# A change to a kernel

A Trainium2 kernel in raw Bass. Each change is traced through the code before it is run; then its result is given, and at the end why.

## The inputs

From the reference program:

~~~python
kernel_name = 'mk_hybrid_d1_jaxref_r8_27fb6d'
~~~

The reference program's inputs, by name, type and shape:

~~~text
L0_attn_a_hidden_states: float32 [2, 512, 512]
L0_attn_a_in_proj_w: float32 [18560, 512]
L0_attn_a_conv_w: float32 [10240, 1, 4]
L0_attn_a_conv_b: float32 [10240]
L0_attn_a_dt_bias: float32 [128]
L0_attn_a_A_log: float32 [128]
L0_attn_a_D: float32 [128]
L0_attn_a_norm_w: float32 [8192]
L0_attn_a_out_proj_w: float32 [512, 8192]
L0_attn_b_weight: float32 [512, 512]
L0_attn_b_mask: int32 [512, 512]
L0_ffn_gate_w: float32 [16, 512]
L0_ffn_w_gate_up: float32 [16, 256, 512]
L0_ffn_w_down: float32 [16, 512, 128]
L0_ffn_shared_w_gate_up: float32 [1024, 512]
L0_ffn_shared_w_down: float32 [512, 512]
~~~

## The kernel

This version passes the check below. Parts that the changes do not touch are left out, as marked.

~~~python
import concourse.bass as bass
from concourse import mybir
from contextlib import ExitStack
TOK, HID = 1024, 512
BATCH = 2
SEQ = TOK // BATCH
HEADS, HD, STATE, GROUPS = 128, 64, 128, 8
DIN = HEADS * HD
GW = DIN // GROUPS
GH = HEADS // GROUPS
TAPS = 4
EPS = 1e-5
P = 128
TT = TOK // P
CH = SEQ // P
KT = HID // P
XT = GW // P
CONV = 2 + XT
EXPERTS, SHARED = 16, 4
BLOCKS = EXPERTS + SHARED
def hybrid_layer(nc, x_d, wconv_d, wgate_d, wout_d, wdt_d, cpar_d, gpar_d, dtb_d, alog_d,
                 wsp_d, mask_d, wr_d, wffn_d, out_d, heads_scratch, rows_scratch):
    f32, f32r, bf16 = mybir.dt.float32, mybir.dt.float32r, mybir.dt.bfloat16
    i32, u32 = mybir.dt.int32, mybir.dt.uint32
    ALU = mybir.AluOpType
    ACT = mybir.ActivationFunctionType
    AX = mybir.AxisListType.X
    ctx = ExitStack()
    with ctx:
        def sb(name, shape, dt=f32):
            return ctx.enter_context(nc.sbuf_tensor(name, shape, dt))
        def sem(name):
            return ctx.enter_context(nc.semaphore(name))
        X = sb("X", [P, TT, HID])
        xh = sb("xh", [P, KT, TOK], f32r)
        xl = sb("xl", [P, KT, TOK], f32r)
        NRAW = 4
        raw = sb("raw", [P, NRAW, HID])
        wh = sb("wh", [P, 10, HID], f32r)
        wl = sb("wl", [P, 10, HID], f32r)
        ah = sb("ah", [P, 2, 4, P], f32r)
        al = sb("al", [P, 2, 4, P], f32r)
        cv = sb("cv", [P, 4, SEQ])
        BT = sb("BT", [P, TOK])
        CT = sb("CT", [P, TOK])
        Bt = sb("Bt", [P, TT, P])
        G = sb("G", [P, TT, P])
        Y = sb("Y", [P, TT, GW])
        xs = sb("xs", [P, 2, CH, P])
        xd = sb("xd", [P, CH - 1, P])
        L = sb("L", [P, 4, SEQ])
        S = sb("S", [P, 2, CH - 1, P])
        yo = sb("yo", [P, CH - 1, P])
        gt = sb("gt", [P, 2, HID])
        junk = sb("junk", [P, 2, HID], bf16)
        hp = sb("hp", [P, TT, 5, GH])
        rows = sb("rows", [P, TOK], bf16)
        cpar = sb("cpar", [P, CONV, TAPS + 1])
        gpar = sb("gpar", [P, XT + GH])
        ident = sb("ident", [P, P])
        pick_last = sb("pick_last", [P, P])
# ... lines 62 to 91 left out
        bank = [ctx.enter_context(nc.psum_tensor(f"bank{n}", [P, HID], f32)) for n in range(8)]
        TR, LB, DG, SO = 3, (4, 5), 6, 7
        def b4(n):
            return bank[n][:, :].rearrange("p (a b) -> p a b", a=4)
        Yf = Y[:, :, :].rearrange("p a b -> p (a b)")
        HPW = TT * 5 * GH
# ... lines 98 to 122 left out
        NCONV, NGATE = CONV * BATCH, 2 * TT
        NBIG = NCONV + NGATE + TT
        UNITS = XT * BATCH
        PIECES = CONV + 2 * KT + XT
        per = {}
        def counted(name, n):
            s = sem(name)
            per[name] = (s, n)
            return name
        w_hi = counted("w_hi", PIECES)
        w_lo = counted("w_lo", PIECES - XT)
        wo_lo = counted("wo_lo", XT)
        big_mm = counted("big_mm", NBIG)
        res_ok = counted("res_ok", TT)
        tap0 = counted("tap0", NCONV)
        taps = counted("taps", NCONV * 3)
        conv_th = counted("conv_th", NCONV)
        conv_1p = counted("conv_1p", NCONV)
        conv_ok = counted("conv_ok", NCONV)
        tr_mm = counted("tr_mm", 2 + 2 + UNITS + 2 * TT)
        tr_act = counted("tr_act", 2 + UNITS)
        g_ok = counted("g_ok", 2)
        row_mm = counted("row_mm", 2 * UNITS)
        decay_ok = counted("decay_ok", 2 * UNITS)
        lg_ok = counted("lg_ok", 2 * UNITS)
        xs_ok = counted("xs_ok", UNITS)
        xd_ok = counted("xd_ok", UNITS)
        st_mm = counted("st_mm", UNITS)
        s_step = counted("s_step", 2 * UNITS)
        s_ok = counted("s_ok", UNITS)
        off_mm = counted("off_mm", UNITS)
        off_ok = counted("off_ok", UNITS)
        diag_mm = counted("diag_mm", UNITS)
        ydiag_ok = counted("ydiag_ok", UNITS)
        y_ok = counted("y_ok", UNITS)
        gate_th = counted("gate_th", NGATE)
        gate_ok = counted("gate_ok", NGATE)
        y_gated = counted("y_gated", NGATE)
# ... lines 161 to 168 left out
        cpar_in, gpar_in, hp_in, rows_in = sem("cpar_in"), sem("gpar_in"), sem("hp_in"), sem("rows_in")
        f_hi = counted("f_hi", 6)
        f_lo = counted("f_lo", 6)
# ... lines 172 to 177 left out
        a_lo = counted("a_lo", 4)
# ... lines 179 to 186 left out
        FIT = BLOCKS // 2
        def inc(instr, name, n=1):
            instr.then_inc(per[name][0], n)
        def now(eng, name, i, n):
            eng.wait_ge(per[name][0], per[name][1] * (i + 1) + n)
        def before(eng, name, i, n):
            eng.wait_ge(per[name][0], per[name][1] * i + n)
        def credit(eng, names):
            for name in names:
                eng.sem_inc(per[name][0], per[name][1])
        def phase_end(eng, n):
            eng.drain().then_inc(phase, 1)
            eng.wait_ge(phase, 4 * n)
        W_SLOT = [0, 1, 2, 3, 4, 5, 6, 7, 8, 9, 2, 3, 4, 5, 0, 1, 8, 9, 2, 3, 4, 5, 6, 7, 8, 9]
        W_LAST = ([2 * p + 2 for p in range(CONV)] + [NCONV + TT] * KT + [NCONV + 2 * TT] * KT + [NBIG] * XT)
        W_TICK = [0, 0] + [2 * p - 3 for p in range(2, CONV)] + [16, 16, 17, 18, 20, 21, 22, 23] \
            + [28, 29, 30, 31, 32, 33, 36, 36]
        def earlier(slots, p):
            for q in range(p - 1, -1, -1):
                if slots[q] == slots[p]:
                    return q, False
            for q in range(len(slots) - 1, p - 1, -1):
                if slots[q] == slots[p]:
                    return q, True
        def w_slot_free(eng, i, p):
            q, prev = earlier(W_SLOT, p)
            (before if prev else now)(eng, big_mm, i, W_LAST[q])
        R_SLOT = [p % NRAW for p in range(PIECES)]
        R_COUNT = [R_SLOT.count(n) for n in range(NRAW)]
        def raw_arrived(eng, i, p):
            n = R_SLOT[p]
            eng.wait_ge(raw_in[n], (i * R_COUNT[n] + R_SLOT[:p + 1].count(n)) * 16)
        def piece_split(eng, i, p, wait=now):
            if p < PIECES - XT:
                wait(eng, w_lo, i, p + 1)
            else:
                wait(eng, wo_lo, i, p - (PIECES - XT) + 1)
        def big_bank(k):
            return k % 3
        def big_bank_free(eng, i, k):
            q, wait = (k - 3, now) if k >= 3 else (max(q for q in range(NBIG) if q % 3 == k), before)
            if q < NCONV:
                wait(eng, taps, i, 3 * q + 3)
            elif q < NCONV + NGATE:
                wait(eng, gate_ok, i, q - NCONV + 1)
            else:
                wait(eng, res_ok, i, q - NCONV - NGATE + 1)
        TR_ORDER = ["B0", "B1", "G0", "G1"] + [f"x{u}" for u in range(UNITS)] \
            + [f"y{t}.{m}" for t in range(TT) for m in range(2)]
        def tr_done(eng, i, what):
            now(eng, tr_mm, i, TR_ORDER.index(what) + 1)
        def tr_bank_free(eng, i, what):
            n = TR_ORDER.index(what)
            last, wait = (TR_ORDER[n - 1], now) if n else (TR_ORDER[-1], before)
            if last[0] == "B":
                wait(eng, tr_act, i, int(last[1]) + 1)
            elif last[0] == "G":
                wait(eng, g_ok, i, int(last[1]) + 1)
            elif last[0] == "x":
                wait(eng, tr_act, i, 2 + int(last[1:]) + 1)
            else:
                t, m = map(int, last[1:].split("."))
                wait(eng, y_lo, i, 2 * t + m + 1)
        T_B, T_G, T_X, A_, B_, C_, D_ = 3, 6, 8, 9, 10, 11, 11
        def unit(u):
            return u // 2, u % 2
        NORM_AT = NCONV + NGATE + 2
        def y_evac(k):
            first = NCONV + NGATE
            if k == first - 3:
                return [(0, 0)]
            if k == first - 1:
                return [(0, 1)]
            t = k - first
            return [(t, 0), (t, 1)] if 1 <= t < TT else []
        def conv_unit(k):
            return k // 2, k % 2
        def gate_unit(k):
            return (k - NCONV) // TT, (k - NCONV) % TT
        PH_LN0, PH_PREP, PH_MIXER, PH_LN1, PH_FFN1, PH_LN2, PH_SP, PH_LN3, PH_FFN2 = range(1, 10)
        PREP = dict(scan=21, tokc=29, diff=30, tables=31, cend=30, act=38)
        FFN_ORDER = [("gu", 0, 0), ("gu", 0, 1), ("dn", 0, 0), ("gu", 1, 0), ("dn", 0, 1), ("gu", 1, 1),
                     ("dn", 1, 0), ("dn", 1, 1)]
        DN_LAST = (TT, 2 * TT)
        A_LAST = (4, 8, 12, 16)
        def dn_index(a, t):
            return a * TT + t
        block = ctx.enter_context(nc.Block())
        @block.sync
        def _(sp):
            xv = x_d.rearrange("(t p) h -> p t h", p=P)
            for n in range(4):
                sp.dma_start(X[:, 2 * n:2 * n + 2, :], xv[:, 2 * n:2 * n + 2, :]).then_inc(x_in[n], 16)
            sp.dma_start(raw[:, 3, :], wdt_d).then_inc(dtw_in, 16)
            sp.dma_start(dtb[:, :], dtb_d).then_inc(par_in, 16)
            sp.dma_start(alog[:, :], alog_d).then_inc(par_in, 16)
            sp.dma_start(rraw[:, :, :], wr_d).then_inc(rt_in, 16)
            sp.wait_ge(dve_self, 1)
            with sp.Fori(0, GROUPS) as i:
                before(sp, conv_ok, i, NCONV)
                sp.dma_start(cpar[:, :, :], cpar_d[i]).then_inc(cpar_in, 16)
                before(sp, wo_lo, i, XT)
                before(sp, ydiag_ok, i, UNITS)
                sp.dma_start(gpar[:, :], gpar_d[i]).then_inc(gpar_in, 16)
                for p in range(PIECES):
                    q, prev = earlier(R_SLOT, p)
                    piece_split(sp, i, q, before if prev else now)
                    if p < CONV:
                        src = wconv_d[i, p]
                    elif p < CONV + 2 * KT:
                        src = wgate_d[i, p - CONV]
                    else:
                        src = wout_d[i, p - CONV - 2 * KT]
                    sp.dma_start(raw[:, R_SLOT[p], :], src).then_inc(raw_in[R_SLOT[p]], 16)
            now(sp, w_lo, GROUPS - 1, PIECES - XT)
            now(sp, wo_lo, GROUPS - 1, XT)
            for run in range(2):
                if run == 0:
                    sp.wait_ge(phase, 4 * PH_MIXER)
                    sp.dma_start(wsp, wsp_d.rearrange("k p n -> p k n")).then_inc(sp_in, 16)
                    sp.dma_start(mski, mask_d.rearrange("k p n -> p k n")).then_inc(spm_in, 16)
                with sp.Fori(run * FIT, run * FIT + FIT) as i:
                    for p in range(6):
                        if p < NRAW:
                            before(sp, f_lo, i, {0: 5, 1: 6, 2: 3, 3: 4}[p])
                        else:
                            now(sp, f_lo, i, p - NRAW + 1)
                        sp.dma_start(raw[:, p % NRAW, :], wffn_d[(i - run * FIT) * 6 + p]).then_inc(
                            fraw_in[p % NRAW], 16)
            sp.wait_ge(phase, 4 * PH_FFN2)
            sp.dma_start(out_d.rearrange("(t p) h -> p t h", p=P), X[:, :, :]).then_inc(out_done, 16)
            sp.wait_ge(out_done, 16)
        def fraw_arrived(eng, i, p):
            eng.wait_ge(fraw_in[p % NRAW], 16 * (i * (2 if p % NRAW < 2 else 1) + (2 if p >= NRAW else 1)))
        @block.gpsimd
        def _(pool):
            credit(pool, (w_lo, conv_1p, conv_ok, xd_ok, y_ok, y_gated, f_lo, a_lo))
            steps = [0]
            def step(instr):
                steps[0] += 1
                instr.then_inc(pool_self, 1)
                pool.wait_ge(pool_self, steps[0])
            step(pool.memset(ident[:, :], 0.0))
# ... lines 330 to 353 left out
            step(pool.memset(comb[:, EXPERTS:BLOCKS, :], 0.5))
            pool.sem_inc(const_ok, 1)
            phase_end(pool, PH_LN0)
            phase_end(pool, PH_PREP)
            with pool.Fori(0, GROUPS) as i:
                for k in range(NBIG + 4):
                    for p in range(PIECES - XT):
                        if W_TICK[p] == k:
                            now(pool, w_hi, i, p + 1)
                            inc(pool.tensor_tensor(wl[:, W_SLOT[p], :], raw[:, R_SLOT[p], :],
                                                   wh[:, W_SLOT[p], :], ALU.subtract), w_lo)
                    u = k - (D_ + 1)
                    if 0 <= u < UNITS:
                        pair, b = unit(u)
                        now(pool, ydiag_ok, i, u + 1)
                        now(pool, off_ok, i, u + 1)
                        dst = Y[:, b * CH + 1:(b + 1) * CH, pair * P:(pair + 1) * P]
                        inc(pool.tensor_tensor(dst, dst, yo[:, :, :], ALU.add), y_ok)
                    kc = k - 1
                    if 0 <= kc < NCONV:
                        tile, b = conv_unit(kc)
                        dst = cv[:, kc % 4, :] if tile >= 2 else (BT, CT)[tile][:, b * SEQ:(b + 1) * SEQ]
                        now(pool, conv_th, i, kc + 1)
                        inc(pool.tensor_scalar(gt[:, kc % 2, :], gt[:, kc % 2, :], 1.0, None, ALU.add), conv_1p)
                        now(pool, conv_1p, i, kc + 1)
                        inc(pool.tensor_tensor(dst, dst, gt[:, kc % 2, :], ALU.mult), conv_ok)
                    u = k - (B_ - 1)
                    if 0 <= u < UNITS:
                        pair, b = unit(u)
                        if u == 0:
                            pool.wait_ge(hp_in, 16 * (i + 1))
                        now(pool, xs_ok, i, u + 1)
                        if u:
                            now(pool, st_mm, i, u)
                        else:
                            before(pool, st_mm, i, UNITS)
                        inc(pool.tensor_tensor(
                            xd[:, :, :].rearrange("p c (h d) -> p c h d", d=HD),
                            xs[:, u % 2, 0:CH - 1, :].rearrange("p c (h d) -> p c h d", d=HD),
                            hp[:, b * CH:b * CH + CH - 1, 3, 2 * pair:2 * pair + 2].unsqueeze(3)
                            .to_broadcast([P, CH - 1, 2, HD]), ALU.mult), xd_ok)
                    kg = k - 1
                    if NCONV <= kg < NCONV + NGATE:
                        half, t = gate_unit(kg)
                        n = kg - NCONV
                        now(pool, gate_ok, i, n + 1)
                        now(pool, y_ok, i, UNITS // 2 * (half + 1))
                        dst = Y[:, t, half * HID:(half + 1) * HID]
                        inc(pool.tensor_tensor(dst, dst, gt[:, n % 2, :], ALU.mult), y_gated)
            phase_end(pool, PH_MIXER)
            phase_end(pool, PH_LN1)
# ... lines 405 to 410 left out
                    def w_part(p):
                        now(pool, f_hi, i, p + 1)
                        inc(pool.tensor_tensor(wl[:, p, :], raw[:, p % NRAW, :], wh[:, p, :],
                                               ALU.subtract), f_lo)
                    def a_part(j):
                        now(pool, a_hi, i, j + 1)
                        inc(pool.tensor_tensor(al[:, j % 2, :, :].rearrange("p a b -> p (a b)"),
                                               gt[:, j % 2, :],
                                               ah[:, j % 2, :, :].rearrange("p a b -> p (a b)"),
                                               ALU.subtract), a_lo)
# ... lines 421 to 429 left out
        def _(act):
            credit(act, (w_hi, tap0, conv_th, tr_act, g_ok, decay_ok, gate_th, sq_ok, nrm_sd, y_hi, f_hi, f_th, a_hi))
            steps = [0]
            def step(instr):
                steps[0] += 1
                instr.then_inc(act_step, 1)
                return steps[0]
            def layer_norm(n):
                act.wait_ge(ln_mv, TT * (n + 1))
                nc.scalar.activation(sd8[:, :], mv[:, :, 1], ACT.Sqrt, bias=eps_c[:, 0:1]).then_inc(ln_sd, 1)
                for t in range(TT):
                    act.wait_ge(ln_tr, n * TT + t + 1)
                    nc.scalar.activation(xh[:, :, t * P:(t + 1) * P], b4(t), ACT.Copy).then_inc(ln_hi, 1)
            act.wait_ge(const_ok, 1)
            layer_norm(0)
            act.wait_ge(dtw_in, 16)
            nc.scalar.activation(wh[:, 0, :], raw[:, 3, :], ACT.Copy).then_inc(act_step, 1)
            steps[0] += 1
            act.wait_ge(par_in, 32)
# ... lines 449 to 480 left out
            with act.Fori(0, GROUPS) as i:
                before(act, off_ok, i, UNITS)
                before(act, xd_ok, i, UNITS)
                before(act, decay_ok, i, 2 * UNITS)
                act.dma_start(hp[:, :, :, :].rearrange("p a b c -> p (a b c)"),
                              heads_scratch[i]).then_inc(hp_in, 16)
                before(act, row_mm, i, 2 * UNITS)
                act.dma_start(rows[0:3 * GH, :], rows_scratch[i]).then_inc(rows_in, 16)
                for k in range(NBIG + 4):
                    for p in range(PIECES):
                        if W_TICK[p] == k:
                            raw_arrived(act, i, p)
                            w_slot_free(act, i, p)
                            kt = p - (PIECES - XT)
                            if kt == 0:
                                act.wait_ge(gpar_in, 16 * (i + 1))
                            scale = gpar[:, kt:kt + 1] if kt >= 0 else 1.0
                            inc(nc.scalar.activation(wh[:, W_SLOT[p], :], raw[:, R_SLOT[p], :], ACT.Copy,
                                                     scale=scale), w_hi)
                    if k - T_G in (1, 2):
                        b = k - T_G - 1
                        tr_done(act, i, f"G{b}")
                        if b == 0:
                            before(act, lg_ok, i, 2 * UNITS)
                        inc(nc.scalar.activation(G[:, b * CH:(b + 1) * CH, :], b4(TR), ACT.Copy,
                                                 scale=0.25), g_ok)
                    if k - T_B in (1, 2):
                        b = k - T_B - 1
# ... lines 509 to 514 left out
                    if 0 <= u < UNITS:
                        pair, b = unit(u)
                        tr_done(act, i, f"x{u}")
                        if u == 0:
                            before(act, tr_mm, i, len(TR_ORDER))
                            before(act, sq_ok, i, NGATE)
                        inc(nc.scalar.activation(Y[:, b * CH:(b + 1) * CH, pair * P:(pair + 1) * P], b4(TR),
                                                 ACT.Copy, scale=0.5), tr_act)
                    if k < NCONV:
                        tile, b = conv_unit(k)
                        if k == 0:
                            act.wait_ge(cpar_in, 16 * (i + 1))
                        now(act, big_mm, i, k + 1)
                        if tile >= 2 and k - 4 < 4:
                            before(act, tr_mm, i, TR_ORDER.index(f"x{UNITS - 4 + k - 4}") + 1)
                        elif tile >= 2:
                            tr_done(act, i, f"x{k - 8}")
                        elif tile == 0:
                            before(act, tr_mm, i, 4)
                        else:
                            before(act, off_mm, i, UNITS)
                        dst = cv[:, k % 4, :] if tile >= 2 else (BT, CT)[tile][:, b * SEQ:(b + 1) * SEQ]
                        inc(nc.scalar.activation(dst, bank[big_bank(k)][:, :], ACT.Identity,
                                                 scale=cpar[:, tile, TAPS - 1:TAPS],
                                                 bias=cpar[:, tile, TAPS:TAPS + 1]), tap0)
                    kc = k - 1
                    if 0 <= kc < NCONV:
                        tile, b = conv_unit(kc)
                        src = cv[:, kc % 4, :] if tile >= 2 else (BT, CT)[tile][:, b * SEQ:(b + 1) * SEQ]
                        now(act, taps, i, 3 * kc + 3)
                        if kc >= 2:
                            now(act, conv_ok, i, kc - 1)
                        else:
                            before(act, y_gated, i, NGATE)
                        inc(nc.scalar.activation(gt[:, kc % 2, :], src, ACT.Tanh, scale=0.5), conv_th)
                    u = k - A_
                    if 0 <= u < UNITS:
                        pair, b = unit(u)
                        for h in range(2):
                            n = 2 * u + h
                            if n == 0:
                                act.wait_ge(hp_in, 16 * (i + 1))
                            now(act, row_mm, i, n + 1)
                            if u >= 2:
# ... lines 559 to 561 left out
                            for c in range(CH):
                                last = nc.scalar.activation(
                                    L[:, n % 4, c * P:(c + 1) * P], bank[LB[h]][:, c * P:(c + 1) * P], ACT.Exp,
                                    bias=hp[:, b * CH + c, 0, 2 * pair + h:2 * pair + h + 1])
                            inc(last, decay_ok)
                    if NCONV <= k < NCONV + NGATE:
                        n = k - NCONV
                        now(act, big_mm, i, k + 1)
                        if n >= 2:
                            now(act, y_gated, i, n - 1)
                        else:
                            now(act, conv_ok, i, NCONV)
                        inc(nc.scalar.activation(gt[:, n % 2, :], bank[big_bank(k)][:, :], ACT.Tanh,
                                                 scale=0.5), gate_th)
                    ks = k - 2
                    if NCONV <= ks < NCONV + NGATE:
                        half, t = gate_unit(ks)
                        n = ks - NCONV
                        now(act, y_gated, i, n + 1)
                        if n == 0:
                            before(act, ss_ok, i, 1)
# ... lines 583 to 603 left out
            for run in range(2):
                if run == 0:
                    act.wait_ge(sp_ok, 1)
                    for kt in range(KT):
                        nc.scalar.activation(wh[:, 6 + kt, :], wsp[:, kt, :], ACT.Copy).then_inc(sp_ok, 1)
                else:
                    layer_norm(2)
# ... lines 611 to 617 left out
                    def w_part(p):
                        fraw_arrived(act, i, p)
                        e, kind = divmod(p, 3)
                        if kind < 2:
                            before(act, u_mm, i, 2 * e + 2)
                        else:
                            before(act, dn_mm, i, DN_LAST[e])
                        inc(nc.scalar.activation(wh[:, p, :], raw[:, p % NRAW, :], ACT.Copy), f_hi)
# ... lines 626 to 643 left out
                        w_part(p)
                    for j in range(1, 4):
                        hidden(j)
                phase_end(act, PH_FFN1 if run == 0 else PH_FFN2)
        @block.vector
        def _(dve):
            credit(dve, (wo_lo, taps, lg_ok, xs_ok, s_step, s_ok, off_ok, ydiag_ok, gate_ok,
                         ss_ok, nrm_ok, y_lo, res_ok, f_hg, f_h, dn_acc, c_ok))
            steps = [0]
            def step(instr):
                steps[0] += 1
                instr.then_inc(dve_self, 1)
                dve.wait_ge(dve_self, steps[0])
                return steps[0]
            TS, STT, TTn = nc.vector.tensor_scalar, nc.vector.scalar_tensor_tensor, nc.vector.tensor_tensor
            def layer_norm(n):
                for t in range(TT):
# ... lines 661 to 669 left out
                def lo(t):
                    dve.wait_ge(ln_hi, n * TT + t + 1)
                    TTn(xl[:, :, t * P:(t + 1) * P], b4(t), xh[:, :, t * P:(t + 1) * P],
                        ALU.subtract).then_inc(ln_lo, 1)
                for t in range(TT):
                    if t >= 2:
# ... lines 676 to 726 left out
            step(TS(hp_all[:, :, :, 2, :].rearrange("p g t h -> p (g t) h"),
                    hp_all[:, :, :, 2, :].rearrange("p g t h -> p (g t) h"), 0.5, None, ALU.mult))
            assert steps[0] == PREP["tables"], steps
            phase_end(dve, PH_PREP)
            with dve.Fori(0, GROUPS) as i:
                for k in range(NBIG + 4):
                    for p in range(PIECES - XT, PIECES):
                        if W_TICK[p] == k:
                            kt = p - (PIECES - XT)
                            now(dve, w_hi, i, p + 1)
                            inc(STT(wl[:, W_SLOT[p], :], raw[:, R_SLOT[p], :], gpar[:, kt:kt + 1],
                                    wh[:, W_SLOT[p], :], ALU.mult, ALU.subtract), wo_lo)
                    u = k - B_
                    if 0 <= u < UNITS:
                        pair, b = unit(u)
                        now(dve, st_mm, i, u + 1)
                        if u >= 2:
                            now(dve, off_mm, i, u - 1)
# ... lines 745 to 756 left out
                    if k < NCONV:
                        tile, b = conv_unit(k)
                        dst = cv[:, k % 4, :] if tile >= 2 else (BT, CT)[tile][:, b * SEQ:(b + 1) * SEQ]
                        now(dve, tap0, i, k + 1)
                        for s in range(1, TAPS):
                            if s > 1:
                                now(dve, taps, i, 3 * k + s - 1)
                            last = STT(dst[:, s:SEQ], bank[big_bank(k)][:, 0:SEQ - s],
                                       cpar[:, tile, TAPS - 1 - s:TAPS - s], dst[:, s:SEQ], ALU.mult, ALU.add)
                            inc(last, taps)
                    u = k - (B_ - 1)
                    if 0 <= u < UNITS:
                        pair, b = unit(u)
                        now(dve, tr_act, i, 2 + u + 1)
                        if u == 0:
                            dve.wait_ge(hp_in, 16 * (i + 1))
                        if u >= 2:
                            now(dve, diag_mm, i, u - 1)
                            now(dve, xd_ok, i, u - 1)
                        else:
                            before(dve, diag_mm, i, UNITS - 1 + u)
                            before(dve, xd_ok, i, UNITS - 1 + u)
                        inc(TTn(xs[:, u % 2, :, :].rearrange("p c (h d) -> p c h d", d=HD),
                                Y[:, b * CH:(b + 1) * CH, pair * P:(pair + 1) * P]
                                .rearrange("p c (h d) -> p c h d", d=HD),
                                hp[:, b * CH:(b + 1) * CH, 1, 2 * pair:2 * pair + 2].unsqueeze(3)
                                .to_broadcast([P, CH, 2, HD]), ALU.mult), xs_ok)
                    u = k - C_
                    if 0 <= u < UNITS:
                        pair, b = unit(u)
                        now(dve, off_mm, i, u + 1)
                        if u:
                            now(dve, y_ok, i, u)
                        else:
                            before(dve, y_ok, i, UNITS)
                        so = bank[SO][:, 0:(CH - 1) * P].rearrange("p (c h d) -> p c h d", c=CH - 1, d=HD)
                        inc(TTn(yo[:, :, :].rearrange("p c (h d) -> p c h d", d=HD), so,
                                hp[:, b * CH + 1:(b + 1) * CH, 2, 2 * pair:2 * pair + 2].unsqueeze(3)
                                .to_broadcast([P, CH - 1, 2, HD]), ALU.mult), off_ok)
                        now(dve, diag_mm, i, u + 1)
                        if u == 0:
                            dve.wait_ge(gpar_in, 16 * (i + 1))
                        for h in range(2):
                            hs = slice(pair * P + h * HD, pair * P + (h + 1) * HD)
# ... lines 801 to 840 left out
            for run in range(2):
                if run == 0:
# ... lines 843 to 852 left out
                    TTn(wv, wv, mon[:, :, :].rearrange("p k n -> p (k n)").unsqueeze(2)
                        .to_broadcast([P, KT * HID // 32, 32]), ALU.mult).then_inc(sp_ok, 1)
                    for kt in range(KT):
                        dve.wait_ge(sp_ok, 2 + kt)
# ... lines 857 to 873 left out
                TTn(pr[:, :, :], lg, r8[:, :].unsqueeze(2).to_broadcast([P, TT, EXPERTS]),
                    ALU.subtract).then_inc(rt_dve, 1)
                dve.wait_ge(rt_dve, run * 3 + 3)
                step(nc.vector.tensor_reduce(r8[:, :], pr[:, :, :], axis=AX, op=ALU.add))
# ... lines 878 to 925 left out
        def _(pe):
            mm = nc.tensor.matmul
            credit(pe, (big_mm, tr_mm, row_mm, st_mm, off_mm, diag_mm, out_half, g_mm, u_mm, dn_mm))
            def three(out, hi, lo, w_hi_, w_lo_, first, last, data_left):
                pairs = ((hi, w_hi_), (hi, w_lo_), (lo, w_hi_)) if data_left else \
                    ((w_hi_, hi), (w_hi_, lo), (w_lo_, hi))
                for n, (l, r) in enumerate(pairs):
                    got = mm(out, l, r, start=first and n == 0, stop=last and n == 2)
                return got
            def layer_norm(n):
                for t in range(TT):
                    pe.wait_ge(ln_xn, n * TT + t + 1)
                    for kt in range(KT):
                        last = nc.tensor.transpose(b4(t)[:, kt, :], gt[:, t % 2, kt * P:(kt + 1) * P],
                                                   ident[:, :])
                    last.then_inc(ln_tr, 1)
# ... lines 942 to 961 left out
            with pe.Fori(0, GROUPS) as i:
                def y_transpose(t, m):
                    now(pe, y_gated, i, TT * m + t + 1)
                    tr_bank_free(pe, i, f"y{t}.{m}")
                    for j in range(4):
                        col = m * HID + j * P
                        last = nc.tensor.transpose(b4(TR)[:, j, :], Y[:, t, col:col + P], ident[:, :])
                    inc(last, tr_mm)
                for k in range(NBIG):
# ... lines 971 to 1007 left out
                    if 0 <= u < UNITS:
                        pair, b = unit(u)
                        now(pe, xd_ok, i, u + 1)
                        if u >= 2:
                            now(pe, off_ok, i, u - 1)
                        elif u == 1:
                            now(pe, s_ok, i, 1)
                        else:
                            before(pe, off_ok, i, UNITS)
                            now(pe, tr_act, i, 2)
                        for c in range(CH - 1):
                            last = mm(b4(SO)[:, c, :], Bt[:, b * CH + c, :], xd[:, c, :], start=True, stop=True)
                        inc(last, st_mm)
                    if k - T_B in (0, 1):
                        b = k - T_B
                        now(pe, conv_ok, i, b + 1)
                        tr_bank_free(pe, i, f"B{b}")
                        for c in range(CH):
                            t = b * CH + c
                            last = nc.tensor.transpose(b4(TR)[:, c, :], BT[:, t * P:(t + 1) * P], ident[:, :])
                        inc(last, tr_mm)
                    if k - T_G in (0, 1):
                        b = k - T_G
                        now(pe, conv_ok, i, 2 + b + 1)
                        tr_bank_free(pe, i, f"G{b}")
                        for c in range(CH):
                            t = b * CH + c
                            last = mm(b4(TR)[:, c, :], BT[:, t * P:(t + 1) * P], CT[:, t * P:(t + 1) * P],
                                      start=True, stop=True)
                        inc(last, tr_mm)
                    u = k - T_X
                    if 0 <= u < UNITS:
                        now(pe, conv_ok, i, 4 + u + 1)
                        tr_bank_free(pe, i, f"x{u}")
                        for c in range(CH):
                            last = nc.tensor.transpose(b4(TR)[:, c, :], cv[:, u % 4, c * P:(c + 1) * P],
                                                       ident[:, :])
                        inc(last, tr_mm)
                    u = k - A_
                    if 0 <= u < UNITS:
                        pair, b = unit(u)
                        if u == 0:
                            pe.wait_ge(rows_in, 16 * (i + 1))
# ... lines 1051 to 1061 left out
                    if 0 <= u < UNITS:
# ... lines 1063 to 1073 left out
                        if u:
                            now(pe, ydiag_ok, i, u)
                        else:
                            before(pe, ydiag_ok, i, UNITS)
                        for h in range(2):
                            for c in range(CH):
                                last = mm(b4(DG)[:, c, h * HD:(h + 1) * HD],
                                          L[:, (2 * u + h) % 4, c * P:(c + 1) * P],
                                          xs[:, u % 2, c, h * HD:(h + 1) * HD], start=True, stop=True)
                        inc(last, diag_mm)
                    if k == NCONV + NGATE - 4:
                        y_transpose(0, 0)
                    if k == NCONV + NGATE - 2:
                        y_transpose(0, 1)
            phase_end(pe, PH_MIXER)
            layer_norm(1)
            phase_end(pe, PH_LN1)
            for run in range(2):
                if run == 0:
                    pe.wait_ge(dve_self, PREP["tables"] + 2)
                    mm(bank[7][:, 0:KT * HID // 32], blocks32[:, :], msum[:, :, :].rearrange("p k n -> p (k n)"),
                       start=True, stop=True).then_inc(pe_step, 1)
                    pe.wait_ge(dve_self, PREP["tables"] + 5)
                else:
# ... lines 1098 to 1148 left out
def kernel(**inputs):
# ... lines 1150 to 1153 left out
    def contraction_first(w):
        return w.T.reshape(w.shape[1] // P, P, w.shape[0]).transpose(1, 0, 2)
# ... lines 1156 to 1160 left out
    def by_group(b, c, xx):
        tail = b.shape[1:]
        return np.concatenate([b.reshape(GROUPS, 1, P, *tail), c.reshape(GROUPS, 1, P, *tail),
                               xx.reshape(GROUPS, XT, P, *tail)], axis=1)
# ... lines 1165 to 1174 left out
    gpar = np.concatenate([norm, dres], axis=2)
# ... lines 1176 to 1190 left out
    aps = [nc.dram_tensor(k + "_d", v.shape, mybir.dt.from_np(v.dtype), kind="ExternalInput").ap()
           for k, v in arrays.items()]
    out = nc.dram_tensor("out", (TOK, HID), mybir.dt.float32, kind="ExternalOutput").ap()
    heads = nc.dram_tensor("heads_scratch", (GROUPS, P, TT * 5 * GH), mybir.dt.float32, kind="Internal").ap()
    rows = nc.dram_tensor("rows_scratch", (GROUPS, 3 * GH, TOK), mybir.dt.bfloat16, kind="Internal").ap()
# ... lines 1196 to 1199 left out
~~~

## The check

Each version is built for the chip and then run in the instruction-level simulator with its race detector on. The run must end, and the outputs must be finite and agree with the reference within bounds. A version can fail by a data race, a semaphore race, a deadlock, NaN or inf, wrong values, a read of memory that it has not written, or a refusal by the build. The simulator fills memory that was never written with NaN and refuses most reads of bytes that still belong to an earlier tile. The race detector takes semaphore waits and drains, with what follows from them, as order. Queue order serves between TensorE's matmuls and transposes, except in the row-tile case below; on another engine it does not order a compute instruction's write after an earlier compute instruction's read, whatever the distance. It also counts as data races, when nothing orders them, two engines on one PSUM bank and 32-partition quadrant, reads included; two matmuls from different row tiles of one tiling mode into one bank and quadrant; and two Pool instructions in which different Q7 cores both read or both write the same 16 partitions, the cores being counted from each operand's start partition. A wait on an engine's compute instruction covers its earlier compute instructions. Most reads of SBUF or PSUM bytes last written under another tensor's name are refused, padding included.

## Change 1, to the kernel above

~~~diff
--- before.py
+++ after.py
@@ -46,8 +46,8 @@
         Bt = sb("Bt", [P, TT, P])
         G = sb("G", [P, TT, P])
         Y = sb("Y", [P, TT, GW])
-        xs = sb("xs", [P, 2, CH, P])
-        xd = sb("xd", [P, CH - 1, P])
+        xs = sb("xs", [P, 3, CH, P])
+        xd = sb("xd", [P, 2, CH - 1, P])
         L = sb("L", [P, 4, SEQ])
         S = sb("S", [P, 2, CH - 1, P])
         yo = sb("yo", [P, CH - 1, P])
@@ -137,8 +137,10 @@
         tap0 = counted("tap0", NCONV)
         taps = counted("taps", NCONV * 3)
         conv_th = counted("conv_th", NCONV)
-        conv_1p = counted("conv_1p", NCONV)
-        conv_ok = counted("conv_ok", NCONV)
+        EARLY = 9
+        conv_early = counted("conv_early", EARLY)
+        conv_1p = counted("conv_1p", NCONV - EARLY)
+        conv_late = counted("conv_late", NCONV - EARLY)
         tr_mm = counted("tr_mm", 2 + 2 + UNITS + 2 * TT)
         tr_act = counted("tr_act", 2 + UNITS)
         g_ok = counted("g_ok", 2)
@@ -247,6 +249,11 @@
             else:
                 t, m = map(int, last[1:].split("."))
                 wait(eng, y_lo, i, 2 * t + m + 1)
+        def conv_done(eng, i, n):
+            if n <= EARLY:
+                now(eng, conv_early, i, n)
+            else:
+                now(eng, conv_late, i, n - EARLY)
         T_B, T_G, T_X, A_, B_, C_, D_ = 3, 6, 8, 9, 10, 11, 11
         def unit(u):
             return u // 2, u % 2
@@ -283,7 +290,7 @@
             sp.dma_start(rraw[:, :, :], wr_d).then_inc(rt_in, 16)
             sp.wait_ge(dve_self, 1)
             with sp.Fori(0, GROUPS) as i:
-                before(sp, conv_ok, i, NCONV)
+                before(sp, taps, i, 3 * NCONV)
                 sp.dma_start(cpar[:, :, :], cpar_d[i]).then_inc(cpar_in, 16)
                 before(sp, wo_lo, i, XT)
                 before(sp, ydiag_ok, i, UNITS)
@@ -320,7 +327,7 @@
             eng.wait_ge(fraw_in[p % NRAW], 16 * (i * (2 if p % NRAW < 2 else 1) + (2 if p >= NRAW else 1)))
         @block.gpsimd
         def _(pool):
-            credit(pool, (w_lo, conv_1p, conv_ok, xd_ok, y_ok, y_gated, f_lo, a_lo))
+            credit(pool, (w_lo, conv_1p, conv_late, xd_ok, y_ok, y_gated, f_lo, a_lo))
             steps = [0]
             def step(instr):
                 steps[0] += 1
@@ -357,6 +364,21 @@
             phase_end(pool, PH_PREP)
             with pool.Fori(0, GROUPS) as i:
                 for k in range(NBIG + 4):
+                    u = k - (B_ - 1)
+                    if 0 <= u < UNITS:
+                        pair, b = unit(u)
+                        if u == 0:
+                            pool.wait_ge(hp_in, 16 * (i + 1))
+                        now(pool, xs_ok, i, u + 1)
+                        if u >= 2:
+                            now(pool, st_mm, i, u - 1)
+                        else:
+                            before(pool, st_mm, i, UNITS - 1 + u)
+                        inc(pool.tensor_tensor(
+                            xd[:, u % 2, :, :].rearrange("p c (h d) -> p c h d", d=HD),
+                            xs[:, u % 3, 0:CH - 1, :].rearrange("p c (h d) -> p c h d", d=HD),
+                            hp[:, b * CH:b * CH + CH - 1, 3, 2 * pair:2 * pair + 2].unsqueeze(3)
+                            .to_broadcast([P, CH - 1, 2, HD]), ALU.mult), xd_ok)
                     for p in range(PIECES - XT):
                         if W_TICK[p] == k:
                             now(pool, w_hi, i, p + 1)
@@ -370,28 +392,12 @@
                         dst = Y[:, b * CH + 1:(b + 1) * CH, pair * P:(pair + 1) * P]
                         inc(pool.tensor_tensor(dst, dst, yo[:, :, :], ALU.add), y_ok)
                     kc = k - 1
-                    if 0 <= kc < NCONV:
-                        tile, b = conv_unit(kc)
-                        dst = cv[:, kc % 4, :] if tile >= 2 else (BT, CT)[tile][:, b * SEQ:(b + 1) * SEQ]
+                    if EARLY <= kc < NCONV:
                         now(pool, conv_th, i, kc + 1)
                         inc(pool.tensor_scalar(gt[:, kc % 2, :], gt[:, kc % 2, :], 1.0, None, ALU.add), conv_1p)
-                        now(pool, conv_1p, i, kc + 1)
-                        inc(pool.tensor_tensor(dst, dst, gt[:, kc % 2, :], ALU.mult), conv_ok)
-                    u = k - (B_ - 1)
-                    if 0 <= u < UNITS:
-                        pair, b = unit(u)
-                        if u == 0:
-                            pool.wait_ge(hp_in, 16 * (i + 1))
-                        now(pool, xs_ok, i, u + 1)
-                        if u:
-                            now(pool, st_mm, i, u)
-                        else:
-                            before(pool, st_mm, i, UNITS)
-                        inc(pool.tensor_tensor(
-                            xd[:, :, :].rearrange("p c (h d) -> p c h d", d=HD),
-                            xs[:, u % 2, 0:CH - 1, :].rearrange("p c (h d) -> p c h d", d=HD),
-                            hp[:, b * CH:b * CH + CH - 1, 3, 2 * pair:2 * pair + 2].unsqueeze(3)
-                            .to_broadcast([P, CH - 1, 2, HD]), ALU.mult), xd_ok)
+                        now(pool, conv_1p, i, kc - EARLY + 1)
+                        inc(pool.tensor_tensor(cv[:, kc % 4, :], cv[:, kc % 4, :], gt[:, kc % 2, :],
+                                               ALU.mult), conv_late)
                     kg = k - 1
                     if NCONV <= kg < NCONV + NGATE:
                         half, t = gate_unit(kg)
@@ -487,16 +493,6 @@
                 before(act, row_mm, i, 2 * UNITS)
                 act.dma_start(rows[0:3 * GH, :], rows_scratch[i]).then_inc(rows_in, 16)
                 for k in range(NBIG + 4):
-                    for p in range(PIECES):
-                        if W_TICK[p] == k:
-                            raw_arrived(act, i, p)
-                            w_slot_free(act, i, p)
-                            kt = p - (PIECES - XT)
-                            if kt == 0:
-                                act.wait_ge(gpar_in, 16 * (i + 1))
-                            scale = gpar[:, kt:kt + 1] if kt >= 0 else 1.0
-                            inc(nc.scalar.activation(wh[:, W_SLOT[p], :], raw[:, R_SLOT[p], :], ACT.Copy,
-                                                     scale=scale), w_hi)
                     if k - T_G in (1, 2):
                         b = k - T_G - 1
                         tr_done(act, i, f"G{b}")
@@ -520,6 +516,16 @@
                             before(act, sq_ok, i, NGATE)
                         inc(nc.scalar.activation(Y[:, b * CH:(b + 1) * CH, pair * P:(pair + 1) * P], b4(TR),
                                                  ACT.Copy, scale=0.5), tr_act)
+                    for p in range(PIECES):
+                        if W_TICK[p] == k:
+                            raw_arrived(act, i, p)
+                            w_slot_free(act, i, p)
+                            kt = p - (PIECES - XT)
+                            if kt == 0:
+                                act.wait_ge(gpar_in, 16 * (i + 1))
+                            scale = gpar[:, kt:kt + 1] if kt >= 0 else 1.0
+                            inc(nc.scalar.activation(wh[:, W_SLOT[p], :], raw[:, R_SLOT[p], :], ACT.Copy,
+                                                     scale=scale), w_hi)
                     if k < NCONV:
                         tile, b = conv_unit(k)
                         if k == 0:
@@ -543,7 +549,7 @@
                         src = cv[:, kc % 4, :] if tile >= 2 else (BT, CT)[tile][:, b * SEQ:(b + 1) * SEQ]
                         now(act, taps, i, 3 * kc + 3)
                         if kc >= 2:
-                            now(act, conv_ok, i, kc - 1)
+                            conv_done(act, i, kc - 1)
                         else:
                             before(act, y_gated, i, NGATE)
                         inc(nc.scalar.activation(gt[:, kc % 2, :], src, ACT.Tanh, scale=0.5), conv_th)
@@ -570,7 +576,7 @@
                         if n >= 2:
                             now(act, y_gated, i, n - 1)
                         else:
-                            now(act, conv_ok, i, NCONV)
+                            conv_done(act, i, NCONV)
                         inc(nc.scalar.activation(gt[:, n % 2, :], bank[big_bank(k)][:, :], ACT.Tanh,
                                                  scale=0.5), gate_th)
                     ks = k - 2
@@ -647,7 +653,7 @@
                 phase_end(act, PH_FFN1 if run == 0 else PH_FFN2)
         @block.vector
         def _(dve):
-            credit(dve, (wo_lo, taps, lg_ok, xs_ok, s_step, s_ok, off_ok, ydiag_ok, gate_ok,
+            credit(dve, (wo_lo, taps, conv_early, lg_ok, xs_ok, s_step, s_ok, off_ok, ydiag_ok, gate_ok,
                          ss_ok, nrm_ok, y_lo, res_ok, f_hg, f_h, dn_acc, c_ok))
             steps = [0]
             def step(instr):
@@ -730,6 +736,23 @@
             phase_end(dve, PH_PREP)
             with dve.Fori(0, GROUPS) as i:
                 for k in range(NBIG + 4):
+                    u = k - (B_ - 1)
+                    if 0 <= u < UNITS:
+                        pair, b = unit(u)
+                        now(dve, tr_act, i, 2 + u + 1)
+                        if u == 0:
+                            dve.wait_ge(hp_in, 16 * (i + 1))
+                        if u >= 3:
+                            now(dve, diag_mm, i, u - 2)
+                            now(dve, xd_ok, i, u - 2)
+                        else:
+                            before(dve, diag_mm, i, UNITS)
+                            before(dve, xd_ok, i, UNITS)
+                        inc(TTn(xs[:, u % 3, :, :].rearrange("p c (h d) -> p c h d", d=HD),
+                                Y[:, b * CH:(b + 1) * CH, pair * P:(pair + 1) * P]
+                                .rearrange("p c (h d) -> p c h d", d=HD),
+                                hp[:, b * CH:(b + 1) * CH, 1, 2 * pair:2 * pair + 2].unsqueeze(3)
+                                .to_broadcast([P, CH, 2, HD]), ALU.mult), xs_ok)
                     for p in range(PIECES - XT, PIECES):
                         if W_TICK[p] == k:
                             kt = p - (PIECES - XT)
@@ -764,23 +787,12 @@
                             last = STT(dst[:, s:SEQ], bank[big_bank(k)][:, 0:SEQ - s],
                                        cpar[:, tile, TAPS - 1 - s:TAPS - s], dst[:, s:SEQ], ALU.mult, ALU.add)
                             inc(last, taps)
-                    u = k - (B_ - 1)
-                    if 0 <= u < UNITS:
-                        pair, b = unit(u)
-                        now(dve, tr_act, i, 2 + u + 1)
-                        if u == 0:
-                            dve.wait_ge(hp_in, 16 * (i + 1))
-                        if u >= 2:
-                            now(dve, diag_mm, i, u - 1)
-                            now(dve, xd_ok, i, u - 1)
-                        else:
-                            before(dve, diag_mm, i, UNITS - 1 + u)
-                            before(dve, xd_ok, i, UNITS - 1 + u)
-                        inc(TTn(xs[:, u % 2, :, :].rearrange("p c (h d) -> p c h d", d=HD),
-                                Y[:, b * CH:(b + 1) * CH, pair * P:(pair + 1) * P]
-                                .rearrange("p c (h d) -> p c h d", d=HD),
-                                hp[:, b * CH:(b + 1) * CH, 1, 2 * pair:2 * pair + 2].unsqueeze(3)
-                                .to_broadcast([P, CH, 2, HD]), ALU.mult), xs_ok)
+                    kc = k - 1
+                    if 0 <= kc < EARLY:
+                        tile, b = conv_unit(kc)
+                        dst = cv[:, kc % 4, :] if tile >= 2 else (BT, CT)[tile][:, b * SEQ:(b + 1) * SEQ]
+                        now(dve, conv_th, i, kc + 1)
+                        inc(STT(dst, gt[:, kc % 2, :], 1.0, dst, ALU.add, ALU.mult), conv_early)
                     u = k - C_
                     if 0 <= u < UNITS:
                         pair, b = unit(u)
@@ -1016,11 +1028,11 @@
                             before(pe, off_ok, i, UNITS)
                             now(pe, tr_act, i, 2)
                         for c in range(CH - 1):
-                            last = mm(b4(SO)[:, c, :], Bt[:, b * CH + c, :], xd[:, c, :], start=True, stop=True)
+                            last = mm(b4(SO)[:, c, :], Bt[:, b * CH + c, :], xd[:, u % 2, c, :], start=True, stop=True)
                         inc(last, st_mm)
                     if k - T_B in (0, 1):
                         b = k - T_B
-                        now(pe, conv_ok, i, b + 1)
+                        conv_done(pe, i, b + 1)
                         tr_bank_free(pe, i, f"B{b}")
                         for c in range(CH):
                             t = b * CH + c
@@ -1028,7 +1040,7 @@
                         inc(last, tr_mm)
                     if k - T_G in (0, 1):
                         b = k - T_G
-                        now(pe, conv_ok, i, 2 + b + 1)
+                        conv_done(pe, i, 2 + b + 1)
                         tr_bank_free(pe, i, f"G{b}")
                         for c in range(CH):
                             t = b * CH + c
@@ -1037,7 +1049,7 @@
                         inc(last, tr_mm)
                     u = k - T_X
                     if 0 <= u < UNITS:
-                        now(pe, conv_ok, i, 4 + u + 1)
+                        conv_done(pe, i, 4 + u + 1)
                         tr_bank_free(pe, i, f"x{u}")
                         for c in range(CH):
                             last = nc.tensor.transpose(b4(TR)[:, c, :], cv[:, u % 4, c * P:(c + 1) * P],
@@ -1079,7 +1091,7 @@
                             for c in range(CH):
                                 last = mm(b4(DG)[:, c, h * HD:(h + 1) * HD],
                                           L[:, (2 * u + h) % 4, c * P:(c + 1) * P],
-                                          xs[:, u % 2, c, h * HD:(h + 1) * HD], start=True, stop=True)
+                                          xs[:, u % 3, c, h * HD:(h + 1) * HD], start=True, stop=True)
                         inc(last, diag_mm)
                     if k == NCONV + NGATE - 4:
                         y_transpose(0, 0)
~~~

### Trace

1. Hunks in order.
- `xs` gets 3 slots and `xd` gets 2 (SBUF).
- `conv_ok` splits into `conv_early` (9 per trip) and `conv_late` (11); `conv_1p` becomes 11. `conv_done` picks between the two.
- SP gates the `cpar` load on `taps`. Pool's credit list changes.
- Pool: the `xd` block moves to the head of k; conv keeps only kc >= 9.
- ACT: weight pieces move behind the G, B and x copies; two waits become `conv_done`.
- DVE: credits `conv_early`; the `xs` block moves to the head of k with `u % 3`; a new STT serves kc 0..8.
- PE: `xd[:, u % 2, c, :]`, `xs[:, u % 3, ...]`, and three waits through `conv_done`.

2. Constants: TT=8, CH=4, KT=4, XT=8, CONV=10, NCONV=20, NGATE=16, NBIG=44, UNITS=16, PIECES=26. `conv_early` gets one credit of 9 from DVE and 9 increments per trip (kc 0..8). `conv_1p` and `conv_late` get 11 credits and 11 increments (kc 9..19) from Pool. Each has one incrementing engine. At i=0, `conv_done(9)` waits for 18 and `conv_done(10)` for `conv_late` 11+1=12, which is kc=9. The counts agree.

3. Space: growth is 2048 + 1536 = 3584 bytes per partition. The printed tensors sum to about 194344 bytes before the change. Lines 62 to 91 are hidden, so the total cannot be formed; about 15 KB remains under the 208 KiB that the Trainium skill's SBUF page calls usable, before the hidden tensors.

4. Is the new STT right? `STT(dst, gt[:, kc % 2, :], 1.0, dst, ALU.add, ALU.mult)` gives (gt+1)*dst, as the Pool pair did. All operands are 128-partition SBUF, so the VectorE quadrant warning does not apply. For kc=0..3 dst is BT or CT; for kc=4..8 it is `cv[kc % 4]`.

5. Is dst ordered? DVE's own taps on dst ended before ACT's `now(act, taps, i, 3 * kc + 3)`; ACT's tanh reads dst and raises `conv_th`; DVE waits `conv_th` kc+1. So the DVE write follows both the tanh read and the earlier taps by semaphore, not queue order. The next tap0 into `cv[k % 4]` waits `tr_done x{k-8}`, whose transpose waits `conv_done(4+u+1)`: k=8 waits x0, which waits 5, the DVE STT of kc=4. For k=13 it is x5, `conv_done(10)`, the first late unit. BT and CT are released through prior-trip `tr_mm` 4 and `off_mm`.

6. Does splitting the semaphore lose an early completion at the seam on `gt`? Tanh kc waits `conv_done(kc-1)`, meaning unit kc-2, the same slot. kc=9 waits early 8 (unit 7, slot 1); kc=10 waits early 9 (unit 8, slot 0); kc=11 waits late 1 (unit 9). First gate tanh waits late 11, which is unit 19. kc 0 and 1 wait the prior `y_gated`. No slot is skipped. PE's waits also climb through 5..9 before 10, so nothing there depends on late covering early.

7. Late conv on Pool: always cv, since kc=9 is tile 4. The in-place add waits `conv_th`; the multiply waits `conv_1p` kc-8, its own increment (kc=9 waits 1). Closed.

8. `xs` slots. DVE u >= 3 waits `diag_mm` u-2 and `xd_ok` u-2, covering unit u-3: u=3 waits 1, the first reader pair of slot 0; u=15 waits 13, unit 12, slot 0. For u < 3 it waits all 16 of the previous trip, covering slots last used by 15, 13 and 14. Readers use the same `u % 3`; Pool waits `xs_ok` u+1, and PE has waited `xd_ok` u+1 at st_mm, which carries `xs_ok`. Good.

9. `xd` slots. Pool u >= 2 waits `st_mm` u-1, covering unit u-2; u=0 waits 15 of the previous trip (unit 14, slot 0), u=1 waits 16 (unit 15, slot 1). PE reads `u % 2` after `xd_ok` u+1. No overlap. Full `xd` writes precede reads: three chunks written, three read.

10. `cpar`: ACT's tap0 reads precede the taps through `tap0`, and DVE's taps are counted. `before(sp, taps, i, 3 * NCONV)` is 60*i+60, covering all prior reads. The STT no longer needs `cpar`. `hp` is reloaded after `off_ok` and `xd_ok` of unit 15; DVE's last `xs` precedes its last off instruction, so the earlier read is covered.

11. Did reordering drop cover? ACT's pieces carried big_mm waits that the x, G and B copies might have leaned on. Already at k=1 piece 2 (slot 2, previous p=18) waits big_mm 44 of the prior trip, before the first copy at k=4, and each k's tap0 waits `big_mm` k+1. The x copy's own waits (`tr_mm`, `sq_ok`) remain. Raw reuse still passes `w_hi` then `w_lo`. On SO, the st_mm of u >= 2 waits `off_ok` u-1; DVE's S step of unit u-1 (k=u+9) precedes the off of u-2 in that same k, and that pair did not move. The hidden S lines are not examined.

12. Deadlock at a middle trip, k=15. ACT x6 copy waits PE transpose x6 at PE k=14, which waits `conv_done(11)`, Pool kc=10 at k=11. DVE `xs` 6 then waits `tr_act` 9, `diag_mm` 4 (unit 3, PE k=14 by D_) and `xd_ok` 4 (Pool k=12); PE's diag block itself is placed by `C_`, which is 11 too. Pool `xd` 6 waits `xs_ok` 7 and `st_mm` 5 (unit 4, PE k=14). Pool `w_lo` for piece 9 (tick 15) waits ACT's piece, which comes after the x copy and needs raw slot 1 from piece 5 (tick 7). Every edge goes to a smaller k or to an earlier place in the same k.

13. The early conv in DVE: at k=9, kc=8 waits `conv_th` 9, ACT k=9; ACT first needs taps of unit 8 (DVE k=8), `conv_done(7)` (unit 6, DVE k=7), big_mm 10 and x0 from PE k=8. PE x0 waits `conv_done(5)` and `g_ok` 2, given by ACT at k=8 ahead of its tap0. No cycle. At k=1, the tanh of kc=0 itself waits only for taps 3 and the credit.

14. Last trip: k=24 gives u=15. Pool waits `st_mm` 14 and `xs_ok` 16; DVE waits `diag_mm` 13. Pieces at ticks 28 to 36 are past all x work, so the move does not affect them. In step 11's terms, no waiter needed a piece ahead of a same-k copy.

15. Any hidden use of `conv_ok` would break, and a hidden view over `xs` or `xd` could, but no printed line shows one. The riskiest access is the DVE in-place STT on dst and its shared `gt` slot; `now(dve, conv_th, i, kc + 1)` and `conv_done(act, i, kc - 1)` close it. No fault was found; the forecast is a pass, with the hidden lines as residue.

Verdict before the run: it passes the check (chance of passing: 88 in 100).

### Result

The version passed the check.

## Why change 1 passed

A near version deadlocked:

~~~text
DeadlockException: Deadlock detected!
simulate(): machine quiescent with 21 timeline(s) still parked — deadlock:
  Core 0: DVE waits for PE, PE waits for DVE.
  The program has branches, so an instruction said to be still to come may never run.
  Core 0: DVE is stuck at I-2823 (EventSemaphore, just before kernel.py:751): diag_mm (Sem145) is 16 and must be >= 17. PE I-4612 (Matmult, kernel.py:1092) would add 1, but comes 11 instructions after I-4600, where PE is stuck; 15 more instructions would add to it.
  Core 0: PE is stuck at I-4600 (Matmult, kernel.py:1082): s_ok (Sem142) is 17 and must be >= 18. DVE I-2797 (TensorScalarPtr, kernel.py:776) adds 1 on 
~~~

From that version to this one (the hunks that bear on the fault; 2 others are left out):

~~~diff
--- before.py
+++ after.py
@@ -47,6 +47,6 @@
         G = sb("G", [P, TT, P])
         Y = sb("Y", [P, TT, GW])
-        xs = sb("xs", [P, 2, CH, P])
-        xd = sb("xd", [P, CH - 1, P])
+        xs = sb("xs", [P, 3, CH, P])
+        xd = sb("xd", [P, 2, CH - 1, P])
         L = sb("L", [P, 4, SEQ])
         S = sb("S", [P, 2, CH - 1, P])
@@ -743,11 +743,11 @@
                         if u == 0:
                             dve.wait_ge(hp_in, 16 * (i + 1))
-                        if u >= 2:
-                            now(dve, diag_mm, i, u - 1)
-                            now(dve, xd_ok, i, u - 1)
-                        else:
-                            before(dve, diag_mm, i, UNITS - 1 + u)
-                            before(dve, xd_ok, i, UNITS - 1 + u)
-                        inc(TTn(xs[:, u % 2, :, :].rearrange("p c (h d) -> p c h d", d=HD),
+                        if u >= 3:
+                            now(dve, diag_mm, i, u - 2)
+                            now(dve, xd_ok, i, u - 2)
+                        else:
+                            before(dve, diag_mm, i, UNITS)
+                            before(dve, xd_ok, i, UNITS)
+                        inc(TTn(xs[:, u % 3, :, :].rearrange("p c (h d) -> p c h d", d=HD),
                                 Y[:, b * CH:(b + 1) * CH, pair * P:(pair + 1) * P]
                                 .rearrange("p c (h d) -> p c h d", d=HD),
@@ -1092,5 +1092,5 @@
                                 last = mm(b4(DG)[:, c, h * HD:(h + 1) * HD],
                                           L[:, (2 * u + h) % 4, c * P:(c + 1) * P],
-                                          xs[:, u % 2, c, h * HD:(h + 1) * HD], start=True, stop=True)
+                                          xs[:, u % 3, c, h * HD:(h + 1) * HD], start=True, stop=True)
                         inc(last, diag_mm)
                     if k == NCONV + NGATE - 4:
~~~

The riskiest point is DVE's `xs` multiply, now at the head of each k, ahead of the state work under `u = k - B_`. With `B_ - 1` = 9 and `C_` = 11, unit 2 is multiplied at k=11, the k of PE's diag for unit 0.

The near version had the same placement with two slots and `now(dve, diag_mm, i, u - 1)`. In the first trip that is 16+1 = 17, and DVE parked at 16. The PE matmul that would raise `diag_mm`, the last of unit 0's diag, lies 11 instructions behind I-4600, which waits for `s_ok` 18, the second unit's state. At k=11 DVE serves that unit after the head block. The message names DVE's I-2797 as an adder to `s_ok`, and its text is cut off there. Its source line, 776, lies below the parked wait's, among the left-out state lines, but its number is smaller than I-2823, so it is an earlier k's instance, which fits `s_ok` at 16+1 = 17; the instance for the second unit comes after the parked wait. I-4600's own lines and those of the `s_ok` increment are left out.

Here `xs` has three slots, indexed `u % 3` by the writer and by PE's diag read. Unit 2 takes `before(dve, diag_mm, i, UNITS)`, 16 in the first trip, which the credit meets. From u=3, `now(dve, diag_mm, i, u - 2)` asks only for unit u-3, which PE finishes at k=u+8, one k earlier.

The original kernel also waited `u - 1`, but its block stood after the state work. The deciding rule comes from the code: each engine issues its waits in program order, so a wait must not precede its own supplier.

On a chip. No chip run of this version is shown, and a pass in the simulator leaves that open.

The trace in hindsight. The forecast was right. Step 8 fixed the slot counts. Step 12 decided it: `xs` 6 at k=15 needs "diag_mm 4 (unit 3, PE k=14 by D_)", an earlier k. Step 13 is incomplete: before tanh kc=8, ACT's tap0 at k=9 also needs x1, from PE k=9; x1 waits for unit 5's conv and the x0 copy, both ahead of it.

Step 11 left the hidden state lines unexamined, and the PE wait on `s_ok` that closed the near version's loop stands on left-out lines too; step 12's "Every edge" therefore rested partly on unseen code. The result settles, for the simulator, the space doubt of step 3 and the hidden-use doubt of step 15.

To carry over. When a block that waits on a later pipeline stage moves ahead of work feeding that stage on the same queue, recount which unit its wait names and check that an extra buffer slot moves the wait back by one unit.
